# A change to a kernel

A Trainium2 kernel in raw Bass for eight cores. Each change is traced through the code before it is run; then its result is given, and at the end why.

## The inputs

From the reference program:

~~~python
kernel_name = 'mk_seq_postln_d1_jaxref_1024_44a54b'
def setup_inputs(seed: int = 0):
    np.random.seed(seed)
    _w = jnp.asarray
    def _L0_attn_setup():
        import jax, jax.numpy as jnp
        import numpy as np
        import math
        B, T, D = (4, 2048, 1024)
        H = 16
        HD = D // H
        LAT = 128
        ROPE = 32
        EPS = 1e-06
        def rms_norm(x, g):
            rms = jnp.sqrt(jnp.mean(x * x, axis=-1, keepdims=True) + EPS)
            return g * (x / rms)
        key = jax.random.key(seed)
        ks = jax.random.split(key, 7)
        s = lambda fan_in: 1.0 / math.sqrt(fan_in)
        x = jax.random.normal(ks[0], (B, T, D), dtype=jnp.float32)
        Wq = jax.random.normal(ks[1], (D, D), dtype=jnp.float32) * s(D)
        Wkv = jax.random.normal(ks[2], (D, LAT), dtype=jnp.float32) * s(D)
        Wk = jax.random.normal(ks[3], (LAT, H * ROPE), dtype=jnp.float32) * s(LAT)
        Wv = jax.random.normal(ks[4], (LAT, H * (HD - ROPE)), dtype=jnp.float32) * s(LAT)
        Wo = jax.random.normal(ks[5], (D, D), dtype=jnp.float32) * s(D)
        q_g = jnp.ones((HD,), dtype=jnp.float32)
        k_g = jnp.ones((ROPE,), dtype=jnp.float32)
        return {'x': x, 'Wq': Wq, 'Wkv': Wkv, 'Wk': Wk, 'Wv': Wv, 'Wo': Wo, 'q_g': q_g, 'k_g': k_g}
    _L0_attn_in = _L0_attn_setup()
    def _L0_ffn_setup():
        import jax, jax.numpy as jnp
        import numpy as np
        HIDDEN = 1024
        INNER = 4096
        def _weight_quant(w):
            scale = 1.0 / jnp.clip(jnp.mean(jnp.abs(w)), 1e-05)
            wq = jnp.clip(jnp.round(w * scale), -1.0, 1.0) / scale
            return w + jax.lax.stop_gradient(wq - w)
        def _act_quant(x):
            scale = 127.0 / jnp.clip(jnp.max(jnp.abs(x), axis=-1, keepdims=True), 1e-05)
            xq = jnp.clip(jnp.round(x * scale), -128.0, 127.0) / scale
            return x + jax.lax.stop_gradient(xq - x)
        def _bitlinear(x, w):
            return jnp.einsum('bsi,oi->bso', _act_quant(x), _weight_quant(w))
        key = jax.random.key(seed)
        k0, k1, k2, k3 = jax.random.split(key, 4)
        x = jax.random.normal(k0, (4, 2048, HIDDEN), dtype=jnp.float32)
        w_gate = jax.random.normal(k1, (INNER, HIDDEN), dtype=jnp.float32) / np.sqrt(HIDDEN)
        w_up = jax.random.normal(k2, (INNER, HIDDEN), dtype=jnp.float32) / np.sqrt(HIDDEN)
        w_down = jax.random.normal(k3, (HIDDEN, INNER), dtype=jnp.float32) / np.sqrt(INNER)
        return {'x': x, 'w_gate': w_gate, 'w_up': w_up, 'w_down': w_down}
    _L0_ffn_in = _L0_ffn_setup()
    _d = {
        "L0_attn_x": _L0_attn_in["x"],
        "L0_attn_Wq": _L0_attn_in["Wq"],
        "L0_attn_Wkv": _L0_attn_in["Wkv"],
        "L0_attn_Wk": _L0_attn_in["Wk"],
        "L0_attn_Wv": _L0_attn_in["Wv"],
        "L0_attn_Wo": _L0_attn_in["Wo"],
        "L0_attn_q_g": _L0_attn_in["q_g"],
        "L0_attn_k_g": _L0_attn_in["k_g"],
        "L0_ffn_w_gate": _L0_ffn_in["w_gate"],
        "L0_ffn_w_up": _L0_ffn_in["w_up"],
        "L0_ffn_w_down": _L0_ffn_in["w_down"],
    }
    _x0 = _d["L0_attn_x"]
    _d["L0_attn_x"] = jax.random.normal(jax.random.fold_in(jax.random.key(seed), 1), (4, 4096, 1024), dtype=_x0.dtype)
    del _x0
    return _d
~~~

## The kernel

This version passes the check below. Parts that the changes do not touch are left out, as marked.

~~~python
import numpy as np
import concourse.bass as bass
import concourse.mybir as mybir
from contextlib import ExitStack
from concourse.bass_utils import run_bass_kernel_spmd
F32 = mybir.dt.float32
BF16 = mybir.dt.bfloat16
FP8 = mybir.dt.float8e4
I8 = mybir.dt.int8
AF = mybir.ActivationFunctionType
ALU = mybir.AluOpType
AX = mybir.AxisListType.X
# ... lines 13 to 15 left out
OWN = 2048
INNER = 4096
# ... lines 18 to 26 stand in the diff
W_UP = [s for io in range(8) for s in (io, 8 + io)]
W_DOWN = [16 + s for s in range(8)]
class Group:
    def __init__(self, bank, before, late):
        self.done = 0
        self.bank = bank
        self.before = before
        self.out = before + 1
        self.late = late
# ... lines 36 to 39 left out
        self.late = set()
# ... lines 41 to 59 left out
        self.stored = [0, 0]
# ... lines 61 to 63 left out
class Plan:
# ... lines 65 to 69 left out
        self.wready = {}
        self.build()
    def add(self, kind, **of):
        self.steps.append((kind, of))
# ... lines 74 to 76 left out
    def build(self):
        add, ring, count = self.add, self.ring, self.count
        order = []
# ... lines 80 to 89 left out
        slot_of = {}
        landed, used = [0] * 11, [0] * 11
# ... lines 92 to 98 stand in the diff
            kind, a, j = it
            if k >= 9:
# ... lines 101 to 121 left out
        def item_due(lead=2.0):
            if st["item"] >= len(order):
                return False
            it = order[st["item"]]
# ... lines 126 to 132 stand in the diff
                g = ring.take()
                add("mean", a=st["mean"], g=g)
                self.finish(g)
                ring.give(g)
                st["mean"] = None
            it = order[st["item"]]
            st["item"] += 1
            kind, a, b = it
            prefetch()
            k, m = slot_of[it if kind != "keep" else ("sum", a, b)]
            used[k] += 1
            eng = "ACT" if kind == "sum" and b % 2 and st["acts"] else "DVE"
            if eng == "DVE":
                st["dve"] = max(st["dve"], st["now"]) + (2.3 if kind == "sum" else 2.8)
            if kind == "sum":
                add("sum", a=a, b=b, k=k, m=m, eng=eng, abs=st["abs"])
                if eng == "ACT":
                    st["abs"] = (k, used[k])
                else:
                    st["dsum"] = (k, used[k])
                if b == 15:
# ... lines 154 to 172 stand in the diff
                lend.add(k)
                slots.append(k)
            prefetch()
        def withdraw(ks):
            for k in ks:
                lend.discard(k)
                if k in slots:
                    slots.remove(k)
# ... lines 181 to 189 left out
        def use(b):
# ... lines 191 to 217 left out
        old = None
        for p in range(16):
# ... lines 220 to 254 left out
            old = q
# ... lines 256 to 276 left out
        wo_pend = []
# ... lines 278 to 286 left out
        def wo_ln1(ti):
            def project(fh):
                g = ring.take()
                add("wo", ti=ti, fh=fh, g=g)
                self.finish(g)
                ring.give(g)
                self.wo_out[2 * ti + fh] = g
# ... lines 294 to 312 stand in the diff
                if of["gi"] == 0:
# ... lines 314 to 332 stand in the diff
                        if old and not ffn_on[0]:
                            add("den", **old)
                        add("score", pair=1, **of)
                        add("exp", **of)
                        if old and ffn_on[0]:
                            add("den", **old)
                        if old:
                            after_den(old)
                        pend.append(of)
                        n += 1
                        n_step[0] = n
# ... lines 344 to 357 stand in the diff
                ring.late.add(b)
            att_over[0] = True
            while wo_pend:
                wo_step(1)
# ... lines 362 to 380 stand in the diff
                k = wslot(n)
                while wlist[n] not in self.wready:
                    stream_step()
                add("wload", slab=wlist[n], k=k, read=w_read[k], first=w_landed[k] == 0,
                    used=tuple(used))
                w_landed[k] += 1
                w_of[n] = (k, w_landed[k])
                nwl[0] += 1
# ... lines 389 to 400 left out
        def up(u, hs, tiles, between=(), early=None):
# ... lines 402 to 406 left out
            for at, (io, i) in enumerate(order_up):
                if io not in pairs:
# ... lines 409 to 414 left out
                    if io >= 4:
                        try_prologue(u + 1)
# ... lines 417 to 423 stand in the diff
                    g = ring.take()
                    for part in range(2):
                        add("up", u=u, i=i, part=part, w=kk[w], g=g)
                        if early and (at == 14 and (w or part) or at == 15):
# ... lines 428 to 433 stand in the diff
                    if w == 0:
                        k = n_u[0] % 2
# ... lines 436 to 444 left out
                def rest(k=k, g=gs[1], g0=gs[0], i=i, io=io):
                    half = io // 2 - 2
                    stored = hs.stored[half] if hs.index < 2 and i == 1 and io >= 4 else 0
# ... lines 448 to 460 left out
        def tile_parts(u, hs, i):
# ... lines 462 to 470 left out
            def stored(q):
# ... lines 472 to 478 left out
            def first():
# ... lines 480 to 486 left out
        def quant_parts(u, hs, tiles, by_tile=False):
# ... lines 488 to 503 left out
            order = [(q, i) for i in tiles for q in range(4)] if by_tile else [
# ... lines 505 to 509 left out
        def down(u, hs, tiles, out, between=()):
# ... lines 511 to 513 left out
            for fh in range(2):
                acc = {i: ring.take() for i in tiles}
                for kk in range(4):
# ... lines 517 to 522 left out
                    if fh == 0 and kk == 3:
                        for i in tiles:
                            hs.loads[i] += 1
                            add("x1load", u=u, i=i, hs=hs.index, read=hs.read[1],
                                stored=hs.stored[i])
# ... lines 528 to 548 left out
            def store(i, n):
# ... lines 550 to 555 left out
        def ffn():
            add("swgu")
            setA, setB = HSet(0), HSet(1)
            u = 0
# ... lines 560 to 570 stand in the diff
                yield from down(u, setA, (1,), out2)
                u += 1
            wlist[nw[0] + 16:] = (W_UP + W_DOWN) * (7 - u) + W_DOWN
            before = None
            for v in range(u, 8):
                hs = (setA, setB)[(v - u) % 2]
# ... lines 577 to 584 stand in the diff
                if before is not None:
                    between, out = quant_parts(before[0], before[1], (0, 1))
                yield from up(v, hs, (0, 1), between)
# ... lines 588 to 596 left out
        ffn_on = [False]
        ffn_it = None
        credit = 0.0
        xo_on = False
        for part in attention():
# ... lines 602 to 614 stand in the diff
                ffn_it = ffn()
                ffn_on[0] = True
            if ffn_it is not None:
# ... lines 618 to 626 left out
class Waits:
# ... lines 628 to 630 left out
    def wait_ge(self, sem, value):
        if value > self.passed.get(id(sem), 0):
            self.passed[id(sem)] = value
            self.engine.wait_ge(sem, value)
def build_nc():
# ... lines 636 to 646 left out
    dhf = nc.dram_tensor("hflag", [128, 1], F32, kind="ExternalInput").ap()
# ... lines 648 to 651 left out
    P = Plan()
    steps = P.steps
    es = ExitStack()
    with es:
        sem = lambda n: es.enter_context(nc.semaphore(n))
# ... lines 657 to 667 stand in the diff
        wabs = sb("wabs", [128, 48], F32)
        xsA = sb("xsA", [128, 16], F32)
        xsT = sb("xsT", [128, 16], F32)
        xsC = sb("xsC", [128, 16], F32)
# ... lines 672 to 675 left out
        qb = sb("qb", [128, 2048], F32)
        pvb = sb("pvb", [128, 512], F32)[:]
# ... lines 678 to 681 left out
        PSr = ps_sc.rearrange("p (j n) -> p j n", j=4)
# ... lines 683 to 686 left out
        S = sb("S", [128, 8192], F32)
# ... lines 688 to 692 left out
        wbuf4 = [rv(10240 + 1024 * k, 1024) for k in range(NW)]
# ... lines 694 to 709 left out
        woef = S[:, 2048:4096].bitcast(BF16)
        r_t = [S[:, 4096:5120], sb("r_t1", [128, D], F32)[:]]
        n_t = S[:, 5120:6144]
# ... lines 713 to 718 stand in the diff
        ab = lambda name, shape, dt: att.enter_context(nc.sbuf_tensor(name, shape, dt))
# ... lines 720 to 723 left out
        PT = [PTs[:, 2048 * k:2048 * k + 2048] for k in range(NPT)]
        fw.append(PTs[:, 0:4096].bitcast(F32))
        PTr = [p.rearrange("p (j n) -> p j n", j=4) for p in PT]
# ... lines 727 to 732 stand in the diff
        hqT = [[hAE, hA[0][:, 0:2048].bitcast(BF16)], [hBE, hB[0][:, 0:2048].bitcast(BF16)], h1T]
        x1 = [[h[1][:, 2048 + 1024 * i:3072 + 1024 * i] for i in range(2)] for h in (hA, hB)]
        x1.append(x1one)
        s_small, s_wp, s_wo = sem("small_in"), sem("wproj_in"), sem("wo_in")
        s_const, s_gq = sem("constants"), sem("gq_negM")
        s_ld = [sem(f"stream_in{k}") for k in range(11)]
        s_used = [sem(f"stream_used{k}") for k in range(11)]
        s_x = [sem(f"x_in{k}") for k in range(4)]
        s_wq = [sem(f"wq_in{k}") for k in range(4)]
        s_wst, s_fi = sem("weight_stats"), sem("quantized")
        s_fqo = [sem(f"quant_out{k}") for k in range(3)]
        s_wk = sem("work_group")
        s_free = [sem(f"bank_empty{b}") for b in range(8)]
# ... lines 746 to 752 stand in the diff
        s_xo = [sem("xo_in0"), sem("xo_in1")]
        s_x1 = [sem("x1_out0"), sem("x1_out1")]
# ... lines 755 to 761 stand in the diff
        s_dn = sem("down_block")
        s_x1l = [[sem(f"x1_in{a}{i}") for i in range(2)] for a in range(3)]
        s_y = sem("normed2")
        s_Y = [[sem(f"y_out{a}{i}") for i in range(2)] for a in range(3)]
        def tensor_program(pe):
            w = Waits(pe)
            def empty(g):
                if g.late and g.bank < 4:
                    w.wait_ge(s_exp, 640)
                elif g.late:
                    w.wait_ge((s_den, s_pvc)[g.bank - 4], 16)
                elif not g.before:
                    w.wait_ge(s_pair["p3"], P.pair_uses[3])
                w.wait_ge(s_free[g.bank], g.before)
            for kind, o in steps:
# ... lines 777 to 786 left out
                elif kind == "qmm":
                    g, c5, gi = o["g"], o["c5"], o["gi"]
# ... lines 789 to 834 left out
                elif kind == "mean":
                    g, a = o["g"], o["a"]
                    w.wait_ge(s_const, 5)
# ... lines 838 to 841 left out
                elif kind == "score":
                    n, tc, gi, sc, stc = o["n"], o["tc"], o["gi"], o["sc"], o["stc"]
                    if n == 0:
# ... lines 845 to 851 stand in the diff
                        mm = pe.matmul(
                            ps_sc[:, j * 512 + stc:j * 512 + 512],
# ... lines 854 to 857 left out
                    mm.then_inc(s_sc, 1)
                elif kind == "den":
                    n, sc, stc = o["n"], o["sc"], o["stc"]
# ... lines 861 to 867 stand in the diff
                                  stop=(sc == o["smax"] - 1), skip_group_check=True,
                                  tile_position=(0, 32 * j))
                elif kind == "pv":
                    n, gi, sc, stc = o["n"], o["gi"], o["sc"], o["stc"]
                    if sc == 0:
                        w.wait_ge(s_pvc, 4 * o["tc"] + gi)
                    j0 = sc // 2
                    vt = (2 * (j0 // 4) + sc % 2) * 4 + j0 % 4
                    for j in range(4):
                        h = vt * 512 + (4 * gi + j) * 32
                        mm = pe.matmul(ps_pv[32 * j:32 * j + 32, stc:512], vtok[:, h:h + 32],
                                       PT[n % NPT][:, j * 512 + stc:j * 512 + 512],
                                       start=(sc == 0), stop=(sc == o["smax"] - 1),
                                       skip_group_check=True, tile_position=(0, 32 * j))
                    mm.then_inc(s_pv, 1)
# ... lines 883 to 889 stand in the diff
                        mm = pe.matmul(bank[g.bank], outcT[:, a:a + 128],
# ... lines 891 to 893 left out
                elif kind == "up":
                    g, u, i = o["g"], o["u"], o["i"]
                    k, m = o["w"]
                    if o["part"] == 0:
                        w.wait_ge(s_xqT[i], 16 * (u + 1))
                        w.wait_ge(s_wf[k], 16 * m)
# ... lines 900 to 924 left out
        def scalar_program(act):
            w = Waits(act)
            n_th = 0
            for kind, o in steps:
# ... lines 929 to 933 left out
                elif kind == "lnexpk":
# ... lines 935 to 941 left out
                    act.activation(rsb[0], rsb[0], AF.Exp, scale=-0.5).then_inc(s_rsk, 1)
                elif kind == "lnexpq":
# ... lines 944 to 950 left out
                    act.activation(rsb[1], rsb[1], AF.Exp, scale=-0.5).then_inc(s_rsq, 1)
                elif kind == "sum" and o["eng"] == "ACT":
                    k, n = o["k"], 16 * o["a"] + o["b"]
                    w.wait_ge(s_ld[k], 16 * o["m"])
                    w.wait_ge(s_wk, P.proj_done)
                    if o["abs"]:
                        w.wait_ge(s_used[o["abs"][0]], o["abs"][1])
                    act.activation(junk, fw[k], AF.Abs,
# ... lines 959 to 980 stand in the diff
                    w.wait_ge(s_xs, o["u"] + 1)
                    w.wait_ge(s_wk, P.proj_done)
                    w.wait_ge(s_used[P.abs[0]], P.abs[1])
# ... lines 984 to 989 left out
        def vector_program(dve):
            w = Waits(dve)
            n_vec = 0
            n_agg = n_am = 0
            s_of, agg_of = {}, {}
            w.wait_ge(s_small, 48)
            dve.scalar_tensor_tensor(gq, gcol[:, 0:1], 0.125, gcol[:, 1:2],
                                     ALU.mult, ALU.mult).then_inc(s_gq, 1)
            dve.tensor_mul(grow[:, 0:32], grow[:, 0:32], grow[:, 32:64]).then_inc(s_gq, 1)
            w.wait_ge(s_gq, 2)
            dve.tensor_reduce(negM, grow[:, 0:32], AX, ALU.max,
                              apply_absolute_value=True).then_inc(s_gq, 1)
# ... lines 1002 to 1007 stand in the diff
                    w.wait_ge(s_ld[k], 16 * o["m"])
                    dve.tensor_reduce(wabs[:, n:n + 1], fw[k], AX, ALU.add,
                                      apply_absolute_value=True).then_inc(s_used[k], 1)
                elif kind == "wsum":
                    a = o["a"]
                    if o["abs"]:
                        w.wait_ge(s_used[o["abs"][0]], o["abs"][1])
                    w.wait_ge(s_used[o["dsum"][0]], o["dsum"][1])
                    dve.tensor_reduce(wsum[:, a:a + 1], wabs[:, 16 * a:16 * a + 16], AX,
                                      ALU.add).then_inc(s_wst, 1)
                elif kind == "mean":
                    g, a = o["g"], o["a"]
                    w.wait_ge(s_wk, g.done)
                    dve.tensor_scalar(swb[:, a:a + 1], bank[g.bank][:, 0:1],
                                      1.0 / float(INNER * D), 1e-5, ALU.mult,
# ... lines 1023 to 1035 stand in the diff
                                      saturate=False).then_inc(s_fi, 1)
                elif kind == "kvout":
# ... lines 1038 to 1051 left out
                elif kind == "qout":
                    g, a = o["g"], (o["c5"] // 2) * 2048 + o["gi"] * 512
                    w.wait_ge(s_rsq, o["n"] + 1)
                    dve.scalar_tensor_tensor(qn[:, a:a + 512], wide[g.bank][:, 0:512], gq[:, 0:1],
# ... lines 1056 to 1077 stand in the diff
                    w.wait_ge(s_wk, g.done)
                    w.wait_ge(s_xo[ti % 2], 16 * (ti // 2 + 1))
                    dve.tensor_add(half, bank[g.bank], half).then_inc(s_free[g.bank], 1)
                elif kind == "stats1":
                    ti = o["ti"]
                    rt = r_t[ti % 2]
                    for hh in range(2):
                        g = P.wo_out[2 * ti + hh]
                        w.wait_ge(s_free[g.bank], g.out)
                        dve.bn_stats(st6[:, 6 * hh:6 * hh + 6],
                                     rt[:, hh * 512:hh * 512 + 512]).then_inc(s_vec, 1)
                        n_vec += 1
                    w.wait_ge(s_vec, n_vec)
# ... lines 1091 to 1093 left out
                elif kind == "norm1":
# ... lines 1095 to 1097 left out
                    dve.tensor_scalar(rt, rt, mv[:, 0:1], mv[:, 2:3], ALU.subtract,
                                      ALU.mult).then_inc(s_n1, 1)
# ... lines 1100 to 1204 left out
                elif kind == "evict":
                    g, u, i, a = o["g"], o["u"], o["i"], o["hs"]
                    half = x1[a][i][:, o["fh"] * 512:o["fh"] * 512 + 512]
# ... lines 1208 to 1213 left out
                elif kind == "norm2":
# ... lines 1215 to 1228 left out
                    for i in o["tiles"]:
                        p = 1 + i
                        w.wait_ge(s_pw, agg_of[16 + i])
                        dve.tensor_scalar(xx[i], xx[i], mv[:, 4 * p:4 * p + 1],
                                          mv[:, 4 * p + 2:4 * p + 3], ALU.subtract,
                                          ALU.mult).then_inc(s_y, 1)
        def gpsimd_program(pool):
# ... lines 1236 to 1241 left out
            for gi in range(4):
                if gi == 2:
                    pool.dma_start(out=xt[1], in_=dx[1]).then_inc(s_x[1], 16)
                pool.dma_start(out=wq[:, 2048 * gi:2048 * gi + 2048],
                               in_=dwq[gi]).then_inc(s_wq[gi], 16)
            pool.memset(mhalf, -0.5)
            pool.memset(epsc, 1e-6).then_inc(s_const, 1)
            pool.memset(ones32[:], 1.0)
            pool.memset(tri[:], 1.0).then_inc(s_const, 1)
            w.wait_ge(s_const, 2)
            pool.affine_select(tri[:], tri[:], [[1, 128]], ALU.is_ge, 0.0, base=0,
# ... lines 1253 to 1261 stand in the diff
                                   channel_multiplier=1).then_inc(s_bd, 1)
                w.wait_ge(s_bd, 2 * j + 1)
                done = pool.affine_select(at, at, [[0, 32]], ALU.is_ge, 0.0, base=32 * j + 31,
                                          channel_multiplier=-1)
                done.then_inc(s_const if j == 3 else s_bd, 1)
                if j < 3:
                    w.wait_ge(s_bd, 2 * j + 2)
# ... lines 1269 to 1274 left out
            for kind, o in steps:
# ... lines 1276 to 1279 left out
                elif kind == "woload":
                    w.wait_ge(s_rsk, 16)
                    w.wait_ge(s_rsq, 16)
                    for b, p in enumerate(wide):
                        w.wait_ge(s_pair[p], P.pair_uses[b])
# ... lines 1285 to 1302 stand in the diff
                    factor(0)
                elif kind == "norm2":
# ... lines 1305 to 1308 left out
                elif kind == "qround":
# ... lines 1310 to 1312 left out
                    w.wait_ge(s_used[7], P.used[7])
                    w.wait_ge(s_wk, P.proj_done)
# ... lines 1315 to 1320 left out
        def sync_program(sp):
            w = Waits(sp)
            sp.dma_start(out=gcol, in_=dgc).then_inc(s_small, 16)
            sp.dma_start(out=grow, in_=dgr).then_inc(s_small, 16)
            sp.dma_start(out=hflag, in_=dhf).then_inc(s_small, 16)
            stored = [[0, 0], [0, 0], [0, 0]]
            def load_xo(ti):
                sp.dma_start(out=r_t[ti % 2],
                             in_=dxo[ti * 128:ti * 128 + 128, :]).then_inc(s_xo[ti % 2], 16)
            for kind, o in steps:
                if kind == "load":
# ... lines 1332 to 1334 left out
                    w.wait_ge(s_used[k], o["used"])
                    w.wait_ge(s_wk, o["ready"])
                    sp.dma_start(out=fw[k], in_=src).then_inc(s_ld[k], 16)
                elif kind == "qstore":
                    a, b, n = o["a"], o["b"], o["n"]
                    w.wait_ge(s_fi, n + 1)
                    sp.dma_start(out=sW[8 * a + b // 2, :, (b % 2) * 512:(b % 2) * 512 + 512],
                                 in_=fq4[n % 3]).then_inc(s_fqo[n % 3], 16)
                elif kind == "xofirst":
                    w.wait_ge(s_used[8], P.used[8])
                    load_xo(0)
                    load_xo(1)
                elif kind == "store1":
                    ti = o["ti"]
                    w.wait_ge(s_n1, ti + 1)
                    sp.dma_start(out=sx1[ti * 128:ti * 128 + 128, :],
                                 in_=r_t[ti % 2]).then_inc(s_x1[ti % 2], 16)
# ... lines 1352 to 1360 stand in the diff
                    w.wait_ge(s_wk, P.proj_done)
                    w.wait_ge(s_wk, o["read"])
# ... lines 1363 to 1368 left out
                elif kind == "wload":
                    k, slab = o["k"], o["slab"]
# ... lines 1371 to 1376 stand in the diff
                        w.wait_ge(s_fqo[q], 16 * P.wready[slab][q])
                    w.wait_ge(s_wk, o["read"][0])
                    w.wait_ge(s_dn, o["read"][1])
                    sp.dma_start(out=wbuf4[k], in_=sW[slab]).then_inc(s_wf[k], 16)
                elif kind == "qpart":
# ... lines 1382 to 1384 left out
                    if o["fresh"] and a == 0:
                        w.wait_ge(s_used[4], P.used[4])
                        w.wait_ge(s_wk, P.proj_done)
# ... lines 1388 to 1392 left out
                elif kind == "x1load":
# ... lines 1394 to 1396 left out
                    w.wait_ge(s_x1[i], 16 * (u + 1))
                    sp.dma_start(out=x1[a][i],
                                 in_=sx1[ti * 128:ti * 128 + 128, :]).then_inc(s_x1l[a][i], 16)
                elif kind == "ystore":
# ... lines 1401 to 1403 left out
                                 in_=x1[a][i]).then_inc(s_Y[a][i], 16)
                    stored[a][i] += 1
# ... lines 1406 to 1412 stand in the diff
            blk.scalar(scalar_program)
            blk.gpsimd(gpsimd_program)
# ... lines 1415 to 1466 left out
~~~

## The check

Each version is built for the chip and then run in the instruction-level simulator with its race detector on. The run must end, and the outputs must be finite and agree with the reference within bounds. A version can fail by a data race, a semaphore race, a deadlock, NaN or inf, wrong values, a read of memory that it has not written, or a refusal by the build. The simulator fills memory that was never written with NaN and refuses most reads of bytes that still belong to an earlier tile. The race detector takes semaphore waits and drains, with what follows from them, as order. Queue order serves between TensorE's matmuls and transposes, except in the row-tile case below; on another engine it does not order a compute instruction's write after an earlier compute instruction's read, whatever the distance. It also counts as data races, when nothing orders them, two engines on one PSUM bank and 32-partition quadrant, reads included; two matmuls from different row tiles of one tiling mode into one bank and quadrant; and two Pool instructions in which different Q7 cores both read or both write the same 16 partitions, the cores being counted from each operand's start partition. A wait on an engine's compute instruction covers its earlier compute instructions. Most reads of SBUF or PSUM bytes last written under another tensor's name are refused, padding included.

## Change 1, to the kernel above

~~~diff
--- before.py
+++ after.py
@@ -18,9 +18,9 @@
 NPT = 3
 LAG = 2
 NW = 4
+QW = 2
 KEEP = (5, 7, 4)
 RATE = 8.0
-GAP = 24
 T_LOAD = (3.5, 6.0, 4.8)
 EARLY = 3
 QMM = ([(0, c) for c in range(4)], [(0, c) for c in range(4, 8)] + [(1, c) for c in range(8)])
@@ -92,7 +92,7 @@
         self.used = used
         stored = [0, 0, 0]
         st = {"on": False, "load": 0, "item": 0, "q": 0, "mean": None, "now": 0.0, "dma": 0.0,
-              "dve": 0.0, "acts": False, "proj": True, "abs": None, "ffn": 2}
+              "dve": 0.0, "acts": False, "proj": True, "abs": None, "ffn": 2, "half": []}
         due = {}
         ready = [0] * 11
         def may_hold(k, it):
@@ -126,7 +126,14 @@
             if it[0] == "keep":
                 return st["dve"] <= st["now"] + lead
             return it in due and due[it] <= st["now"] + lead and st["dve"] <= st["now"] + lead
-        def stream_step():
+        def stream_half():
+            if st["half"]:
+                st["half"].pop()()
+            elif st["item"] < len(order):
+                stream_step(True)
+        def stream_step(split=False):
+            if st["half"]:
+                st["half"].pop()()
             if st["item"] >= len(order):
                 return
             if st["mean"] is not None and not st["proj"]:
@@ -154,19 +161,26 @@
                     add("wsum", a=a, abs=st["abs"], dsum=st["dsum"])
                     st["mean"] = a
             else:
-                o = st["q"] % 3
-                add("quant", a=a, k=k, m=m, n=st["q"], o=o, stored=stored[o], use=used[k])
-                stored[o] += 1
+                n = st["q"]
+                add("qscale", a=a, k=k, m=m, n=n)
                 st["q"] += 1
             if (kind != "sum" or b < 16 - KEEP[a]) and k in lend:
                 slots.append(k)
             prefetch()
             if kind in ("keep", "quant"):
-                add("qstore", a=a, b=b, n=st["q"] - 1)
-                slab = 8 * a + b // 2
-                if slab in half:
-                    self.wready[slab] = tuple(stored)
-                half.add(slab)
+                def clip(use=used[k]):
+                    o = n % 3
+                    add("quant", k=k, n=n, o=o, stored=stored[o], use=use)
+                    stored[o] += 1
+                    add("qstore", a=a, b=b, n=n)
+                    slab = 8 * a + b // 2
+                    if slab in half:
+                        self.wready[slab] = tuple(stored)
+                    half.add(slab)
+                if split:
+                    st["half"].append(clip)
+                else:
+                    clip()
         half = set()
         def lend_slots(ks):
             for k in ks:
@@ -294,19 +308,26 @@
             def store():
                 add("store1", ti=ti)
                 ln_done[0] = ti + 1
-            return [lambda: project(0), lambda: project(1), lambda: add("stats1", ti=ti), None,
-                    lambda: add("norm1", ti=ti), lambda: add("quant1", ti=ti), None, store]
+            def next_xo():
+                if 0 < ti < 15:
+                    add("xoload", ti=ti + 1)
+            return [lambda: project(0), None, lambda: project(1), lambda: add("stats1", ti=ti),
+                    lambda: (add("norm1", ti=ti), next_xo()), lambda: add("quant1", ti=ti),
+                    None, store]
         def wo_step(n):
             while wo_pend and n:
                 n -= 1
                 w = wo_pend.pop(0)
                 if w:
                     w()
+        def wo_turn(left):
+            if not ffn_on[0] or not in_up[0] or len(wo_pend) >= 2 * left - 4:
+                wo_step(2)
+        in_up = [False]
         recips = []
         def recip():
             if recips:
-                g16, half = recips.pop(0)
-                add("recip", g16=g16, half=half)
+                add("recip", g16=recips.pop(0))
         def after_den(of):
             add("pv", **of)
             if of["sc"] == of["smax"] - 1:
@@ -314,19 +335,25 @@
                     wo_step(1000)
                 g16 = 4 * of["tc"] + of["gi"]
                 add("chain", g16=g16)
-                recips.extend([(g16, 0), (g16, 1)])
+                recips.append(g16)
         def attention():
             pend = []
-            n = masks = 0
+            n = last = 0
+            masks = [0, 0]
             for tc in range(4):
                 for gi in range(4):
                     smax = 8 * tc + 8
                     for sc in range(smax):
                         stc = 128 * (sc // 2 - 4 * tc) if sc >= 8 * tc else 0
-                        if sc >= 8 * tc:
-                            masks += 1
+                        edge = 0 if sc < 8 * tc else 1 + sc % 2
+                        masks[int(ffn_on[0])] += edge == 1
                         of = {"n": n, "tc": tc, "gi": gi, "sc": sc, "smax": smax, "stc": stc,
-                              "masks": masks if sc >= 8 * tc else 0}
+                              "edge": edge, "masks": masks[:] if edge == 1 else [0, 0],
+                              "late": int(ffn_on[0]),
+                              "split": last == 2}
+                        last = edge
+                        if pend and pend[-1]["edge"] == 1 and pend[-1]["late"]:
+                            add("mask", **pend[-1])
                         old = pend.pop(0) if len(pend) == LAG else None
                         chain_next[0] = sc == LAG - 2 or sc == LAG - 3 + smax
                         add("score", pair=0, **of)
@@ -344,14 +371,13 @@
                         if sc >= LAG:
                             recip()
                         if gi or sc >= LAG + 3:
-                            wo_step(2)
+                            wo_turn(smax + LAG - sc if gi == 0 else 0)
                         yield 1
                 for ti in range(4 * tc, 4 * tc + 4):
                     wo_pend.extend(wo_ln1(ti))
             for of in pend:
                 add("den", **of)
                 after_den(of)
-            recip()
             recip()
             for b in range(6):
                 ring.ids.append(b)
@@ -362,19 +388,21 @@
                 yield 1
         wlist = (W_UP + W_DOWN + W_DOWN) * 8
         nwl, nw = [0], [0]
-        more = {"first": None, "order": []}
-        w_read, w_landed = [(0, 0)] * (NW + 8), [0] * (NW + 8)
+        more = {"first": 0, "order": list(range(NW))}
+        w_read, w_landed = [(0, 0)] * (NW + QW + 8), [0] * (NW + QW + 8)
         w_of = {}
         tg_free, hq_n = [None, None], [0, 0]
         xqT_read = [0, 0]
         fetched, factored, n_u, n_q = set(), set(), [0], [0]
         blocks, normed, n_r = [0], [0], [0]
         def wslot(n):
-            if more["first"] is None or n < more["first"]:
-                return n % NW
             return more["order"][(n - more["first"]) % len(more["order"])]
+        def more_w(new):
+            n, old = nwl[0], more["order"]
+            more["order"] = new + [wslot(n + k) for k in range(len(old))]
+            more["first"] = n
         def ahead():
-            return len(more["order"]) or NW
+            return len(more["order"])
         def load_w(upto):
             while nwl[0] < min(upto, len(wlist)):
                 n = nwl[0]
@@ -417,7 +445,7 @@
                     pairs[io] = [w_of[nw[0]], w_of[nw[0] + 1]]
                     nw[0] += 2
                 elif io == 7 and early is not None:
-                    load_w(nw[0] + 2)
+                    load_w(nw[0] + ahead() - 2)
                 kk = pairs[io]
                 gs = []
                 for w in range(2):
@@ -428,6 +456,8 @@
                             early.pop(0)()
                         if part == 0:
                             flush()
+                            if u == 0 and at:
+                                stream_half()
                             yield 4
                     self.finish(g)
                     gs.append(g)
@@ -560,11 +590,15 @@
             while 320 - n_step[0] > 32:
                 while not try_prologue(u):
                     yield None
+                if u == 1:
+                    more_w(list(range(NW, NW + QW)))
                 first, out = tile_parts(u, setA, 0)
+                in_up[0] = True
                 yield from up(u, setA, (0, 1), (), first)
+                in_up[0] = False
                 while first:
                     first.pop(0)()
-                while st["item"] < len(order):
+                while st["item"] < len(order) or st["half"]:
                     stream_step()
                 second, out2 = tile_parts(u, setA, 1)
                 yield from down(u, setA, (0,), out, second)
@@ -577,8 +611,7 @@
                 if v == u + 1:
                     while not att_over[0]:
                         yield None
-                    more["first"], more["order"] = nwl[0], list(range(NW, NW + 8)) + [
-                        (nwl[0] + k) % NW for k in range(NW)]
+                    more_w(list(range(NW + QW, NW + QW + 8)))
                 while not try_prologue(v):
                     yield None
                 between = []
@@ -602,13 +635,12 @@
             st["now"] += 2.75 if ffn_on[0] else 2.25
             if ffn_it is None and not chain_next[0] and st["item"] < n_ffn and item_due():
                 stream_step()
-            elif ffn_it is not None and item_due():
-                stream_step()
             if st["item"] >= n_kept and not xo_on:
                 xo_on = True
                 add("xofirst")
             if st["item"] >= n_ffn and ln_done[0] >= 2 and ffn_it is None:
                 take_back((0, 2, 5, 6))
+                withdraw((1, 3))
                 st["acts"] = False
                 self.abs = st["abs"]
                 st["ffn"] = 1
@@ -657,11 +689,12 @@
         sb = lambda name, shape, dt: es.enter_context(nc.sbuf_tensor(name, shape, dt))
         psb = lambda name, shape, dt: es.enter_context(nc.psum_tensor(name, shape, dt))
         tri = sb("tri", [128, 128], BF16)
-        seen = sb("seen", [128, 32], BF16)
         cst = sb("cst", [128, 128], F32)
         bd32, onesf = cst[:, 0:64].bitcast(BF16), cst[:]
         col = sb("col", [128, 24], F32)
         mhalf, epsc, hflag, gq, negM, swgu = [col[:, k:k + 1] for k in range(6)]
+        hidM = col[:, 21:22]
+        rc = sb("rc", [128, 16], F32)[:]
         gcol, wsum, swb, wscl, sm = [col[:, a:b] for a, b in (
             (6, 8), (8, 11), (11, 14), (14, 17), (17, 21))]
         ones32 = sb("ones32", [128, 32], BF16)
@@ -713,6 +746,8 @@
         xq_t = S[:, 6144:6656].bitcast(BF16)
         outcT = S[:, 6656:7680].bitcast(BF16)
         dsb = S[:, 7680:8192]
+        dT = S[:, 5120:5632]
+        dTc = dT.rearrange("p (b r) -> p b r", r=32)
         sq = [S[:, 512 * k:512 * k + 512].bitcast(BF16) for k in range(4)]
         rsb = [S[:, 2048:3072], S[:, 3072:3584]]
         att = ExitStack()
@@ -727,6 +762,7 @@
         att.close()
         hB = [sb("hB0", [128, 4096], F32)[:], sb("hB1", [128, 4096], F32)[:]]
         hBE = sb("hBE", [128, 4096], BF16)[:]
+        wbuf4 += [qb[:, 1024 * k:1024 * k + 1024] for k in range(QW)]
         wbuf4 += [sb(f"wb{k}", [128, 1024], F32)[:] for k in range(8)]
         wbuf = [w.bitcast(FP8) for w in wbuf4]
         hset = [hA, hB, [hA[0], hA[0]]]
@@ -746,7 +782,9 @@
         s_pair = {p: sem(f"pair_empty_{p}") for p in wide}
         s_sq, s_ln, s_rsk, s_rsq = sem("squares"), sem("lnq"), sem("inv_rms_k"), sem("inv_rms_q")
         s_sc, s_exp, s_mask, s_pv = sem("scores"), sem("exps"), sem("masks"), sem("pv")
+        s_lmask = sem("late_masks")
         s_den, s_pvc, s_outc = sem("den_copied"), sem("pv_copied"), sem("outc")
+        s_dT = sem("den_transposed")
         s_vec = sem("vector_step")
         s_agg, s_add, s_pw = sem("norm_stats"), sem("norm_eps"), sem("norm_factor")
         s_n1, s_q1 = sem("normed1"), sem("quantized1")
@@ -755,7 +793,7 @@
         s_xq = sem("xq_out")
         s_xqT = [sem("xqT_in0"), sem("xqT_in1")]
         s_xs = sem("x_scales")
-        s_wf = [sem(f"slab_in{k}") for k in range(NW + 8)]
+        s_wf = [sem(f"slab_in{k}") for k in range(NW + QW + 8)]
         s_th, s_r = sem("tanh"), sem("h_scales")
         s_hm, s_hq = sem("h_rounded"), sem("h_quantized")
         s_hT = [sem("hqT_in0"), sem("hqT_in1")]
@@ -845,7 +883,7 @@
                         for b, p in enumerate(wide):
                             w.wait_ge(s_pair[p], P.pair_uses[b])
                     else:
-                        w.wait_ge(s_exp, 2 * n - 1 + o["pair"])
+                        w.wait_ge(s_exp, 2 * n if o["split"] else 2 * n - 1 + o["pair"])
                     j0 = sc // 2
                     kc = ((2 * (j0 // 4) + sc % 2) * 4 + gi) * 512 + (j0 % 4) * 128
                     for j in (2 * o["pair"], 2 * o["pair"] + 1):
@@ -861,7 +899,8 @@
                     if sc == 0:
                         w.wait_ge(s_den, 4 * o["tc"] + o["gi"])
                     w.wait_ge(s_exp, 2 * n + 2)
-                    w.wait_ge(s_mask, o["masks"])
+                    w.wait_ge(s_mask, o["masks"][0])
+                    w.wait_ge(s_lmask, o["masks"][1])
                     for j in range(4):
                         pe.matmul(ps_den[32 * j:32 * j + 32, stc:512], ones32[:],
                                   PT[n % NPT][:, j * 512 + stc:j * 512 + 512], start=(sc == 0),
@@ -883,7 +922,7 @@
                 elif kind == "wo":
                     g, ti, fh = o["g"], o["ti"], o["fh"]
                     w.wait_ge(s_wo, 16)
-                    w.wait_ge(s_outc, 8 * (ti // 4) + 8)
+                    w.wait_ge(s_outc, 4 * (ti // 4) + 4)
                     empty(g)
                     for c in range(4):
                         a = c * 512 + (ti % 4) * 128
@@ -959,22 +998,33 @@
                                    accum_out=wabs[:, n:n + 1]).then_inc(s_used[k], 1)
                 elif kind == "exp":
                     n, stc = o["n"], o["stc"]
-                    w.wait_ge(s_gq, 4)
+                    w.wait_ge(s_gq, 6)
                     w.wait_ge(s_used[10], P.used[10])
                     w.wait_ge(s_pv, n - NPT + 1)
-                    for hf in range(2):
-                        w.wait_ge(s_sc, 2 * n + hf + 1)
-                        act.activation(PTr[n % NPT][:, 2 * hf:2 * hf + 2, stc:512],
-                                       PSr[:, 2 * hf:2 * hf + 2, stc:512], AF.Exp,
-                                       bias=negM[:, 0:1]).then_inc(s_exp, 1)
+                    if o["edge"] == 2:
+                        w.wait_ge(s_sc, 2 * n + 2)
+                        act.activation(PTr[n % NPT][:, :, stc:stc + 128],
+                                       PSr[:, :, stc:stc + 128], AF.Exp,
+                                       bias=hidM[:, 0:1]).then_inc(s_exp, 1 if stc < 384 else 2)
+                        if stc < 384:
+                            act.activation(PTr[n % NPT][:, :, stc + 128:512],
+                                           PSr[:, :, stc + 128:512], AF.Exp,
+                                           bias=negM[:, 0:1]).then_inc(s_exp, 1)
+                    else:
+                        for hf in range(2):
+                            w.wait_ge(s_sc, 2 * n + hf + 1)
+                            act.activation(PTr[n % NPT][:, 2 * hf:2 * hf + 2, stc:512],
+                                           PSr[:, 2 * hf:2 * hf + 2, stc:512], AF.Exp,
+                                           bias=negM[:, 0:1]).then_inc(s_exp, 1)
                 elif kind == "chain":
                     g16 = o["g16"]
                     tc = g16 // 4
                     w.wait_ge(s_pv, sum(4 * (8 * t + 8) for t in range(tc))
                               + (g16 % 4 + 1) * (8 * tc + 8))
-                    w.wait_ge(s_outc, 2 * g16)
+                    w.wait_ge(s_dT, g16)
                     w.wait_ge(s_used[9], P.used[9])
                     act.copy(dsb, ps_den).then_inc(s_den, 1)
+                    w.wait_ge(s_outc, g16)
                     act.copy(pvb, ps_pv).then_inc(s_pvc, 1)
                 elif kind == "tanh":
                     g, k, ti = o["g"], o["k"], o["ti"]
@@ -1002,6 +1052,9 @@
             w.wait_ge(s_gq, 3)
             dve.tensor_scalar_mul(negM, negM,
                                   -1.01 * 0.125 * 8.0 * float(np.sqrt(32.0))).then_inc(s_gq, 1)
+            dve.tensor_scalar(hidM, hflag, 1.0, 1e4, ALU.subtract, ALU.mult).then_inc(s_gq, 1)
+            w.wait_ge(s_gq, 5)
+            dve.tensor_add(hidM, hidM, negM).then_inc(s_gq, 1)
             for kind, o in steps:
                 if kind == "sum" and o["eng"] == "DVE":
                     k, n = o["k"], 16 * o["a"] + o["b"]
@@ -1023,13 +1076,15 @@
                                       ALU.max).then_inc(s_free[g.bank], 1)
                     w.wait_ge(s_free[g.bank], g.out)
                     dve.reciprocal(wscl[:, a:a + 1], swb[:, a:a + 1]).then_inc(s_wst, 1)
-                elif kind == "quant":
-                    k, a, n, q = o["k"], o["a"], o["n"], o["o"]
+                elif kind == "qscale":
+                    k, a, n = o["k"], o["a"], o["n"]
                     w.wait_ge(s_ld[k], 16 * o["m"])
                     w.wait_ge(s_wst, 2 * a + 2)
                     w.wait_ge(s_fi, n)
                     dve.tensor_scalar(fi, fw[k], wscl[:, a:a + 1], -1.0, ALU.mult,
                                       ALU.max).then_inc(s_used[k], 1)
+                elif kind == "quant":
+                    k, n, q = o["k"], o["n"], o["o"]
                     w.wait_ge(s_used[k], o["use"])
                     w.wait_ge(s_fqo[q], 16 * o["stored"])
                     dve.tensor_scalar(fq[q], fi, 1.0, None, ALU.min,
@@ -1056,22 +1111,33 @@
                                              rsb[1], ALU.mult,
                                              ALU.mult).then_inc(s_pair[g.bank], 1)
                 elif kind == "recip":
-                    g16, half = o["g16"], o["half"]
-                    tc = g16 // 4
-                    dh = dsb[:, 256 * half:256 * half + 256]
+                    g16 = o["g16"]
+                    tc, c = g16 // 4, (g16 % 4) * 512
                     w.wait_ge(s_den, g16 + 1)
-                    dve.tensor_scalar_max(dh, dh, 1e-30).then_inc(s_vec, 1)
+                    w.wait_ge(s_used[8], P.used[8])
+                    dve.transpose(dT, dsb).then_inc(s_dT, 1)
+                    w.wait_ge(s_dT, g16 + 1)
+                    dve.tensor_scalar_max(rc, dTc[:, :, 0], 1e-30).then_inc(s_vec, 1)
                     n_vec += 1
                     w.wait_ge(s_vec, n_vec)
-                    dve.reciprocal(dh, dh).then_inc(s_vec, 1)
+                    dve.reciprocal(rc, rc).then_inc(s_vec, 1)
+                    n_vec += 1
+                    w.wait_ge(s_vec, n_vec)
+                    dve.transpose(dTc, rc.rearrange("p (b r) -> p b r", r=1)
+                                  .broadcast_to((128, 16, 32))).then_inc(s_vec, 1)
                     n_vec += 1
                     w.wait_ge(s_vec, n_vec)
                     w.wait_ge(s_pvc, g16 + 1)
                     if tc:
                         w.wait_ge(s_wk, P.wo_out[8 * tc - 1].done)
-                    c = (g16 % 4) * 512 + 256 * half
-                    dve.tensor_mul(outcT[:, c:c + 256], pvb[:, 256 * half:256 * half + 256],
-                                   dh).then_inc(s_outc, 1)
+                    dve.tensor_mul(outcT[:, c:c + 512], pvb, dT).then_inc(s_outc, 1)
+                elif kind == "mask":
+                    n, stc = o["n"], o["stc"]
+                    at = PTr[n % NPT][:, :, stc:stc + 128]
+                    w.wait_ge(s_const, 4)
+                    w.wait_ge(s_exp, 2 * n + 2)
+                    dve.tensor_mul(at, at, tri.rearrange("p (r n) -> p r n", r=1)
+                                   .broadcast_to((128, 4, 128))).then_inc(s_lmask, 1)
                 elif kind == "wo":
                     g, ti, fh = o["g"], o["ti"], o["fh"]
                     half = r_t[ti % 2][:, fh * 512:fh * 512 + 512]
@@ -1253,9 +1319,6 @@
                                channel_multiplier=-1)
             pool.memset(bd32, 1.0).then_inc(s_const, 1)
             w.wait_ge(s_const, 3)
-            w.wait_ge(s_small, 48)
-            pool.tensor_scalar(seen[:], bd32[:, 0:32], hflag[:, 0:1], None, ALU.mult).then_inc(s_seen, 1)
-            w.wait_ge(s_seen, 1)
             for j in range(4):
                 at = bd32[:, 32 * j:32 * j + 32]
                 pool.affine_select(at, at, [[0, 32]], ALU.is_ge, 0.0, base=-32 * j,
@@ -1285,18 +1348,13 @@
                     w.wait_ge(s_wk, P.proj_done)
                     pool.memset(onesf, 1.0).then_inc(s_const, 1)
                     pool.dma_start(out=woef, in_=dwo).then_inc(s_wo, 16)
-                elif kind == "exp" and o["masks"]:
+                elif kind == "exp" and o["edge"] == 1 and not o["late"]:
                     n, stc = o["n"], o["stc"]
                     at = PTr[n % NPT][:, :, stc:stc + 128]
                     w.wait_ge(s_exp, 2 * n + 2)
-                    if o["sc"] % 2 == 0:
-                        pool.tensor_tensor(at, at, tri.rearrange("p (r n) -> p r n", r=1)
-                                           .broadcast_to((128, 4, 128)),
-                                           ALU.mult).then_inc(s_mask, 1)
-                    else:
-                        pool.tensor_tensor(at, at, seen[:, 0:1].rearrange("p (r n) -> p r n", r=1)
-                                           .broadcast_to((128, 4, 128)),
-                                           ALU.mult).then_inc(s_mask, 1)
+                    pool.tensor_tensor(at, at, tri.rearrange("p (r n) -> p r n", r=1)
+                                       .broadcast_to((128, 4, 128)),
+                                       ALU.mult).then_inc(s_mask, 1)
                 elif kind == "stats1":
                     n_agg += 1
                     w.wait_ge(s_agg, n_agg)
@@ -1352,9 +1410,10 @@
                     w.wait_ge(s_q1, ti + 1)
                     sp.dma_start(out=sxq[ti * 128:ti * 128 + 128, :],
                                  in_=xq_t).then_inc(s_xq, 16)
-                    if ti + 2 < 16:
-                        w.wait_ge(s_x1[ti % 2], 16 * (ti // 2 + 1))
-                        load_xo(ti + 2)
+                elif kind == "xoload":
+                    ti = o["ti"]
+                    w.wait_ge(s_x1[ti % 2], 16 * (ti // 2))
+                    load_xo(ti)
                 elif kind == "fetch":
                     u = o["u"]
                     w.wait_ge(s_xq, 16 * (2 * u + 2))
@@ -1371,6 +1430,10 @@
                     if o["first"] and k < NW:
                         w.wait_ge(s_wk, P.proj_done)
                         w.wait_ge(s_used[5 + k // 2], P.used[5 + k // 2])
+                    elif o["first"] and k < NW + QW:
+                        w.wait_ge(s_fi, 48)
+                        for q in range(3):
+                            w.wait_ge(s_fqo[q], 256)
                     elif o["first"]:
                         w.wait_ge(s_pv, 320)
                     for q in range(3):
@@ -1406,7 +1469,7 @@
             for a in range(3):
                 for i in range(2):
                     w.wait_ge(s_Y[a][i], 16 * stored[a][i])
-        s_bd, s_seen = sem("bd_steps"), sem("seen_mask")
+        s_bd = sem("bd_steps")
         with nc.Block() as blk:
             blk.tensor(tensor_program)
             blk.vector(vector_program)
~~~

### Trace

1. Hunks in order.
 - Constants: `QW = 2` added, `GAP` removed.
 - `st` gains `"half"`; `stream_half` and `stream_step(split)` split one step into `qscale` and `quant`+`qstore` (`fi`, `fq`, `s_used`, `s_fi`, `s_fqo`).
 - `wo_ln1`: new step list, with `xoload`. `wo_turn` paces it.
 - `recips`: one per group of 512 columns.
 - `attention`: `edge`, `late`, `split`, two mask counts, step `mask`.
 - `more_w`, `wslot`, `ahead`: weight-slot rotation of 4, then 6, then 14.
 - `up` calls `stream_half`; `withdraw((1, 3))` added.
 - Buffers: `seen` out; `hidM` (col 21), `rc`, `dT` = S 5120:5632 and two slots over `qb` in. Semaphores `s_lmask`, `s_dT`; `s_wf` longer.
 - PE, ACT, DVE, Pool and SP programs follow those names.

2. Exp with `hidM`. `(hflag - 1) * 1e4` gives 0 or -10000, then `negM` is added. `hflag` was waited for by `w.wait_ge(s_small, 48)`. `s_gq` counts gq, grow, negM, scaled negM, hidM, sum: 6. The wait for 5 stands before the add and covers the scaled `negM`. ACT waits for 6. Column 21 is outside `sm` (17:21) and inside the 24. A hidden key yields an exponential of zero, where previously the product with `seen` did; the same 128 columns are touched.

3. `s_exp` values. An ordinary step n raises it to 2n+1, then 2n+2. An edge-2 step with stc 0, 128 or 256 has two activations; stc 384 has one with `then_inc(s_exp, 1 if stc < 384 else 2)`. The total is 2 either way. After an edge-2 step both ACT instructions read all four banks, so can PE overwrite early? `2 * n if o["split"]` makes both pairs of the next score wait for the full count, and `split` is `last == 2` of the step just before, across groups also. ACT itself waits for `s_sc` 2n+2 before either. No bank is shared at once. The Trainium skill lists compute increments as 1; an increment of 2 on an ACT instruction is the one unusual form here, and no refusal is stated.

4. Masks. Edge 1 is the even `sc` of the diagonal. For tc=0: sc 0, 2, 4, 6. `masks[int(ffn_on[0])]` and `late` are taken in the same iteration, so the count and engine agree. A late mask of n is added at step n+1, before `den` of n at n+2; an edge-1 step always has the odd `sc` after it. PE waits for both counts. PT slot reuse: ACT at n+3 waits for `s_pv` n+1, whose PE order is behind the den wait. On DVE, `w.wait_ge(s_const, 4)` follows the Pool select on `tri` in Pool's order. Operands start at partition 0. Closed.

5. Removed Pool block. With `seen` go the waits on `s_small` and `s_seen`. The first select on `bd32` still follows `w.wait_ge(s_const, 3)`, which the `bd32` memset raises. `hflag` is no longer read on Pool. Closed.

6. Reciprocal arithmetic. `ones32` makes all 32 rows of a den block equal. A 32x32 block transpose puts den[32b+r] at row r, every column of block b; `dTc[:, :, 0]` is a 128x16 table. The reciprocal is broadcast over 32 and transposed back, so each row of block b carries 1/den[32b+c]. This matches `pvb`. The Trainium skill gives DVE transposes as 32x32 blocks, so the values fit.

7. Reciprocal order. `dsb`: ACT waits for `s_dT` >= g16, which the first transposes raise. `pvb`: ACT waits for `s_outc` >= g16. The inner reads and writes of `dT` and `rc` are separated by `s_dT` and `s_vec` waits. Is the first transpose of g16 ordered after the multiply of g16-1, which reads `dT`? The `s_den` wait is not enough: ACT raises `s_den` before its own wait on `s_outc`. What covers it is a DVE wait in between on a later DVE instruction: `quant` waiting for `s_used[k]` of its `qscale`, `stats1` waiting for `s_vec`, or FFN steps. Groups lie 8 steps apart at least, and stream items run about one per step, so a cover is likely, though the schedule lines are left out.

8. `dT` against `n_t` (S 5120:6144). The uses of `n_t`, presumably around `quant1`, are left out. The contents are clobbered only if live across a recip. The same DVE waits as in step 7 would order it. Open.

9. `w.wait_ge(s_used[8], P.used[8])` in recip 0, about n=10. It needs every use of slot 8 ahead of it on DVE, or DVE blocks itself. `xofirst` shows slot 8 ends by the kept items; the body of `may_hold` is left out. Open, a possible deadlock.

10. `outcT` and `wo`. Four increments per tc, so `4 * (ti // 4) + 4` is right. The multiply at tc>0 waits for `wo_out[8 * tc - 1]`; under `if of["gi"] == 0:` the pending list is flushed with `wo_step(1000)` before that chain, so the matmul is queued ahead of the recip. The last `recip()` is one, for group 15. Closed.

11. `xoload`. It loads ti 2 to 15 into `r_t[ti % 2]`, after `s_x1` >= 16*(ti//2). For ti=2 that is the store of tile 0; for 15 it is the seventh odd store, of 13. SP had already waited for `s_q1` of that tile before its `sxq` store, so the DVE reads are over. The list order puts that store ahead. Closed.

12. Weight slots. Index order is 4 of `rv`, 2 of `qb`, 8 of `wb`, as the branches assume. `more_w` evaluates `wslot` with the old order before assigning. At u=1 all 48 quants have been emitted: `while st["item"] < len(order) or st["half"]`. So `s_fi` 48 and 16 stores per buffer, 256, are reachable and already queued on SP. They clear `fi` and `fq` from `qb`. The prefetch of 6 stays below the 16 kept by `wlist[nw[0] + 16:]`.

13. Split stream. `clip` captures this call's n, k, a and b, with `use` bound at once. The next item pops a pending half first, so `fi` goes qscale n, quant n, qscale n+1; `s_fi` >= n guards it. `slots.append(k)` may queue a reload, which still waits for `s_used`. Closed.

14. Weighing. No printed line gives a certain fault. The riskiest new access is the `dT` transpose over the earlier multiply's read and over `n_t`; intervening DVE self-waits such as `w.wait_ge(s_used[k], o["use"])` probably close it. Second is the `s_used[8]` wait, a possible hang. The forecast is a pass, with a data race as the first alternative.

Verdict before the run: it passes the check (chance of passing: 62 in 100).

### Result

The version deadlocked.

~~~text
DeadlockException: Deadlock detected!
simulate(): machine quiescent with 5 timeline(s) still parked — deadlock:
  Core 0: DVE waits for PL, PL waits for DVE.
  Core 0: DVE is stuck at I-9815 (EventSemaphore, just before kernel.py:1269): h_rounded (Sem196) is 0 and must be >= 1. PL I-14135 (TensorScalarPtr, kernel.py:1376) would add 1, but comes 1 instruction after I-14134, where PL is stuck; 127 more instructions would add to it.
  Core 0: PL is stuck at I-14134 (EventSemaphore, just before kernel.py:1376): stream_used7 (Sem123) is 14 and must be >= 15. DVE I-9883 (TensorScalarPtr, kernel.py:1084) would add 1, but comes 68 instructions after I-9815, where DVE is stuck.
  Core 0: ACT is stuck at I-12630 (EventSemaphore, just before kernel.py:1037): work_group (Sem140) is 134 and must be >= 136. PE I-2574 (Matmult, kernel.py:929) would add 1, but comes 4 instructions after I-2570, where PE is stuck; 244 more instructions would add to it.
  Core 0: PE is stuck at I-2570 (EventSemaphore, just before kernel.py:929): bank_empty6 (Sem147) is 21 and must be >= 22. DVE I-9820 (TensorScalarPtr, kernel.py:1214) would add 1, but comes 5 instructions after I-9815, where DVE is stuck; 96 more instructions would add to it.
  Core 0: SP is stuck at I-14834 (EventSemaphore, just before kernel.py:1453): h_quantized (Sem197) is 0 and must be >= 2. DVE I-9816 (TensorScalarPtr, kernel.py:1269) would add 1, but comes 1 instruction after I-9815, where DVE is stuck; 127 more instructions would add to it.
~~~

## Trying a fix

DVE waits for `h_rounded` 1, which Pool's next instruction would give. Pool waits in `qround` for `stream_used7` 15, but has 14; DVE's `qscale` that gives the fifteenth stands 68 instructions behind its own wait. ACT, PE and SP wait behind DVE. The change removed the attention loop's `item_due` stream steps and put `stream_half` in `up`: 27 calls come before the first `early.pop(0)()` at `at == 14`, w 0, part 1, so at most 13 whole items and one `qscale` (besides those that `load_w` forces). The loop that empties the stream follows `up`, too late. All stream items must precede the early quantization. Draining before its first pop does this; it likely also precedes `qpart`'s wait for the final `s_used[4]`. Moving Pool's wait would expose slot 7.

~~~diff
--- before.py
+++ after.py
@@ -454,4 +454,6 @@
                         add("up", u=u, i=i, part=part, w=kk[w], g=g)
                         if early and (at == 14 and (w or part) or at == 15):
+                            while u == 0 and (st["item"] < len(order) or st["half"]):
+                                stream_step()
                             early.pop(0)()
                         if part == 0:
~~~

The fifteenth slot-7 use now precedes DVE's wait for `h_rounded`, so Pool can go on. The drain uses the existing step function, needs no new buffer or count, and leaves later `stream_half` calls empty. Left-out slot and bank code could still make an earlier drain wait for something behind it. The deadlock may also have hidden a race in the later groups, where `dT` is rewritten after the previous multiply read it. A pass is moderately more likely. Chance of passing: 68 in 100.

The patched version passed the check.

The pass confirms that emptying the stream before the first early pop cures the fault: it ended this deadlock, and no hidden fault showed. The patched version was not run on a chip. The leftover items lose their half-step spacing. Draining before `up` might do too, untested. "All stream items must precede" is too strong: the message needs slot 7's last use. The first `item_due()` branch stays; only the FFN `elif` went. The `qpart` order is a guess. The bound of 13 items holds only if the items left are all kept or quantized ones, since a `sum` takes one `stream_half` call; the order list that would settle this, and the body of the early steps, are left out.

## Why change 1 failed

A wait for a final total, such as `P.used[7]`, is safe only if nothing queued before the last increment on its engine depends on what follows the wait. Here the increments come from the stream items and the total from the plan.

The early pops and the drain after them stood in this order before the change too. What likely protected them was the branch `elif ffn_it is not None and item_due()`, which put items out during the FFN. In-order queues and the waits come from the code and message; a chip with the same queues would hang too (not run).

The trace in hindsight. Step 1 went through the hunks and left out the removed `elif` branch. Steps 12 and 13 then stopped short. Step 12 quoted `while st["item"] < len(order) or st["half"]` and rightly took all 48 quants to be emitted by the end of it, but called their counts reachable without asking what had been queued before it: `early.pop(0)()` inside `up` and `first.pop(0)()` just above. Step 13 closed the split stream on its closure variables and never counted items against `stream_half` calls. With the feeding branch removed in the last `Plan` hunk, every `P.used` reader asked for a check against the new place of the last items.

Step 9 had the right kind of suspicion, a `P.used` wait ahead of its own increments, but on slot 8 in `recip`; the run got past it to the FFN. The forecast of a pass, in step 14 and in the verdict, was wrong. Step 14 ranked a data race on `dT` as first alternative; the failing run reported none before it deadlocked, and the patched version passes with those lines unchanged.

To carry over. When a change delays the instructions that raise a semaphore, find each wait for that semaphore's final total and check that everything queued before the last increment on its engine can finish without that wait passing.
